# A change to a kernel

A Trainium2 kernel in raw Bass. Each change is traced through the code before it is run; then its result is given, and at the end why.

## The inputs

From the reference program:

~~~python
kernel_name = 'mk_gnn_preln_d2_gnn_r8_dc8ca7'
~~~

The reference program's inputs, by name, type and shape:

~~~text
x: float32 [1250, 768]
src: int32 [20000]
dst: int32 [20000]
edge_type_34: int32 [20000]
L0_gnn_W1: float32 [1024, 768]
L0_gnn_att_src1: float32 [8, 128]
L0_gnn_att_dst1: float32 [8, 128]
L0_gnn_b1: float32 [1024]
L0_gnn_W2: float32 [768, 1024]
L0_gnn_att_src2: float32 [1, 768]
L0_gnn_att_dst2: float32 [1, 768]
L0_gnn_b2: float32 [768]
L1_gnn_W_rel: float32 [34, 768, 768]
L1_gnn_W_root: float32 [768, 768]
L1_gnn_b_rgcn: float32 [768]
L1_gnn_W_gcn: float32 [768, 768]
L1_gnn_b_gcn: float32 [768]
~~~

## The kernel

This version passes the check below. Parts that the changes do not touch are left out, as marked.

~~~python
import concourse.bass as bass
from concourse import mybir
from contextlib import ExitStack
import math
P = 128
NODES = 1250
DIM = 768
EDGES = 20000
HEADS, HEAD_DIM = 8, 128
RELATIONS = 34
NEG_SLOPE = 0.2
SOFTMAX_EPS = 1e-16
# ... lines 13 to 15 left out
NT = -(-NODES // P)
LAST = NODES - (NT - 1) * P
NP = NT * P
KD = DIM // P
HID = HEADS * HEAD_DIM
KH = HID // P
HCOLS = HEAD_DIM + 1
EP, EC = 125, EDGES // 125
REL_TILES = (EDGES - RELATIONS) // P + 1 + RELATIONS
REL_TILES += REL_TILES % 2
REL_ROOM = REL_TILES + NT
RING_E = 12
FIRST = 48
GT = 4
GROUPS = (EDGES - NT) // (GT * P) + 1 + NT
GROUPS += -GROUPS % 4
GROUPS_MIN = -(-EDGES // (GT * P))
HEAVY, HEAVY_ROOM = 4096.0, 8
assert EDGES < HEAVY * HEAVY_ROOM and NT * HEAVY_ROOM <= P
WALK = 16
WALKS = GROUPS * GT // WALK
S_SECOND, W_SECOND, W_PAIRS = 5, 0, 4
DST_TILES = GROUPS * GT
F_SRC, F_DLOC, F_REL, F_DREL, FIELDS = 0, 1, 2, 3, 4
TABLE_COLS = -(-REL_TILES // P)
CC = NP + RELATIONS
def gnn_kernel(nc, x, src, dst, etype, W1, as1, ad1, b1, W2, as2, ad2, b2,
               Wrel, Wroot, brg, Wgcn, bgcn, out):
    f32, bf16, i32, i16 = mybir.dt.float32, mybir.dt.bfloat16, mybir.dt.int32, mybir.dt.int16
    f32r = mybir.dt.float32r
    ALU, ACT, AX = mybir.AluOpType, mybir.ActivationFunctionType, mybir.AxisListType
    ds = bass.ds
    def dram(name, shape, dt=f32):
        return nc.dram_tensor(name, shape, dt, kind="Internal").ap()
    slot_table = dram("slot_table", (NP * RELATIONS, 1), i32)
    uv_rows = dram("uv_rows", (2 * HEADS * NT, P))
    m_rows = dram("m_rows", (2 * HEADS * NT, P))
    m2_rows = dram("m2_rows", (2 * NT, P))
    inv_count = dram("inv_count", (NP * RELATIONS, 1))
# ... lines 55 to 60 stand in the diff
        return v.rearrange("(o n) -> o n", o=1).to_broadcast([P, n])
    begins = {}
    top = ExitStack()
    with top:
        def holder(stack):
            def sb(name, shape, dt=f32):
                tensor = stack.enter_context(nc.sbuf_tensor(name, shape, dt))
                begins[name] = nc.sbuf_base - math.prod(shape[1:]) * (2 if dt in (bf16, i16) else 4)
                return tensor
# ... lines 70 to 73 left out
        def over(name, home, at, shape, dt=f32r):
            return nc.alloc_sbuf_tensor_at(name, shape, dt, offset=begins[home] + 4 * at)
        PS = top.enter_context(nc.psum_tensor("PS", [P, 8, 512], f32))
        PSf = PS[:, :, :].rearrange("p b n -> p (b n)")
        def banks(b, n):
            return PSf[:, b * 512:b * 512 + n]
        iota = keep("iota", [P, P])
        iota16 = keep("iota16", [P, NP], i16)
        pidx = keep("pidx", [P, 1])
# ... lines 83 to 90 left out
        rtab = keep("rtab", [P, REL_ROOM])
        rtab_i = rtab[:, :].bitcast(i32)
# ... lines 93 to 96 left out
        weight_at = keep("weight_at", [P, DST_TILES], i32)
# ... lines 98 to 101 left out
        n_groups = keep("n_groups", [1, 1], i32)
        group_tile = keep("group_tile", [1, GROUPS + 1], i32)
        weight = keep("weight", [P, DST_TILES])
# ... lines 105 to 108 left out
        x2 = region_x[:, :].rearrange("p (j i) -> p j i", i=DIM)
# ... lines 110 to 113 left out
        acc = region_h[:, 0:NT * DIM].rearrange("p (j c) -> p j c", c=DIM)
        s_chain, links = sem("dve_chain"), [0]
        def chain(dve):
            def link(ins):
                links[0] += 1
                ins.then_inc(s_chain, 1)
                dve.wait_ge(s_chain, links[0])
# ... lines 121 to 128 left out
        s_moved, moves = sem("sync_dma_done"), [0]
        def all_moved(sp, n):
            moves[0] += n
            sp.wait_ge(s_moved, 16 * moves[0])
        s_sld = [sem(f"slots_gathered{u}") for u in range(2)]
        s_wload = [sem(f"weights_gathered{u}") for u in range(2)]
        def walk(pool, groups, chunks, table, index, result, done):
            for c in chunks:
                with pool.If(groups > c * (WALK // GT)):
                    if c >= 2:
                        pool.wait_ge(done[c % 2], c // 2 * (16 * WALK))
                    for t in range(c * WALK, (c + 1) * WALK):
                        pool.indirect_dma_start(result[:, t:t + 1], None, table,
                                                bass.IndirectOffsetOnAxis(index[:, t:t + 1], 0)).then_inc(done[c % 2], 16)
        def walk_done(pool, groups, done):
            chunks = pool.snap((groups + (WALK // GT - 1)) // (WALK // GT))
            pool.wait_ge(done[0], pool.snap((chunks + 1) // 2 * (16 * WALK)))
            pool.sem_inc(s_go, 1)
            pool.wait_ge(done[1], pool.snap(chunks // 2 * (16 * WALK)))
            pool.sem_inc(s_go, 1)
# ... lines 149 to 170 left out
        def split_project_pe(pe, pj, source, input_ready, xhi, xlo, whi, wlo):
            def turn(j):
                pe.wait_ge(input_ready[0], input_ready[1](j))
                if j:
                    pe.wait_ge(pj.moved, j)
                for k in range(pj.k):
                    last = nc.tensor.transpose(banks(0, 1024)[:, k * P:(k + 1) * P],
                                               source(j)[:, k * P:(k + 1) * P], ident[:, :])
                last.then_inc(pj.turned, 1)
            turn(0)
            for j in range(NT):
# ... lines 182 to 186 left out
                for k in range(pj.k):
                    for n, (x_, w_) in enumerate(((xhi, whi), (xhi, wlo), (xlo, whi))):
                        at = 0
# ... lines 190 to 206 left out
        CT = holder(counts_life)("CT", [P, NT, NP])
        region_p = holder(counts_life)("region_p", [P, NT * NP])
# ... lines 209 to 213 left out
        with ExitStack() as st:
# ... lines 215 to 238 left out
            before = sb("before", [P, NT])
# ... lines 240 to 269 left out
            UV = ((0, 512), (512, 512), (1024, NP - 1024))
# ... lines 271 to 278 left out
                def _(sp):
                    for n, v in enumerate((src, dst, etype)):
                        sp.dma_start(ids[:EP, n, :], v.rearrange("(p c) -> p c", c=EC)).then_inc(s_ids, 16)
                    sp.dma_start(w1, W1.rearrange("(h c) i -> c h i", c=P)).then_inc(s_w1, 16)
                    sp.dma_start(x_sb[:, 0:NT - 1, :], x[0:(NT - 1) * P, :].rearrange("(j p) i -> p j i", p=P)).then_inc(s_x, 16)
                    sp.wait_ge(s_pad, 1)
                    sp.dma_start(x_sb[:LAST, NT - 1, :], x[(NT - 1) * P:NODES, :]).then_inc(s_x, 16)
                    with nc.allow_non_contiguous_dma(reason="attention vectors as columns"):
                        sp.dma_start(att2[:, :, 0], as2.rearrange("o (k p) -> p (o k)", p=P)).then_inc(s_p2, 16)
                        sp.dma_start(att2[:, :, 1], ad2.rearrange("o (k p) -> p (o k)", p=P)).then_inc(s_p2, 16)
                    sp.wait_ge(s_foldd, 1)
                    sp.dma_start(w2_early, W2.rearrange("(o p) c -> p o c", p=P)).then_inc(s_w2r, 16)
                    sp.wait_ge(s_uvr, 3)
                    sp.dma_start(uv_rows.rearrange("(r j) p -> r (j p)", j=NT), uvT).then_inc(s_moved, 16)
                    all_moved(sp, 1)
                @block.gpsimd
                def _(pool):
                    pool.memset(attc[:, :, :].rearrange("p h c -> p (h c)"), 0.0).then_inc(s_attz, 1)
                    pool.memset(x_sb[:, NT - 1, :], 0.0).then_inc(s_pad, 1)
                    pool.iota(iota16[:, :], [[1, NP]], base=0, channel_multiplier=0).then_inc(s_const, 1)
                    pool.iota(iota[:, :], [[1, P]], base=0, channel_multiplier=0,
                              allow_small_or_imprecise_dtypes=True).then_inc(s_const, 1)
                    pool.iota(pidx[:, :], [[1, 1]], base=0, channel_multiplier=1,
                              allow_small_or_imprecise_dtypes=True).then_inc(s_const, 1)
                    pool.wait_ge(s_attz, 1)
                    diagonal = attc[:, :, :].rearrange("p h c -> p (h c)")
                    with nc.allow_non_contiguous_dma(reason="attention vectors as columns"):
                        pool.dma_start(diagonal[:, 0::2 * HEADS + 2], as1.rearrange("h c -> c h")).then_inc(s_att, 16)
                        pool.dma_start(diagonal[:, 1::2 * HEADS + 2], ad1.rearrange("h c -> c h")).then_inc(s_att, 16)
# ... lines 308 to 312 left out
                    def move(j):
                        act.wait_ge(s_t0, j + 1)
                        nc.scalar.copy(h0T[:, j, :, :].rearrange("p k n -> p (k n)"),
                                       banks(2 * (j % 2), KD * P)).then_inc(s_m0, 1)
# ... lines 317 to 456 left out
                    def turn(j):
                        pe.wait_ge(s_h0, j + 1)
                        if j >= 2:
                            pe.wait_ge(s_m0, j - 1)
                        for k in range(KD):
                            last = nc.tensor.transpose(banks(2 * (j % 2), 1024)[:, k * P:(k + 1) * P],
                                                       x_sb[:, j, k * P:(k + 1) * P], ident[:, :])
                        last.then_inc(s_t0, 1)
# ... lines 465 to 542 left out
        with ExitStack() as st:
            sb = holder(st)
            with ExitStack() as st2:
# ... lines 546 to 559 left out
                with nc.Block() as block:
                    @block.sync
                    def _(sp):
                        sp.wait_ge(s_inv, 1)
                        sp.dma_start(inv_count.rearrange("(j p r) o -> p j (r o)", p=P, r=RELATIONS), inv[:, :, :]).then_inc(s_moved, 16)
                        all_moved(sp, 1)
                    @block.scalar
                    def _(act):
                        groups = act.value_load(n_groups[0:1, 0:1], min_val=0, max_val=GROUPS)
                        with act.Fori(0, GROUPS // 2) as i:
                            with act.If(i * 2 < groups):
                                for g in range(2):
                                    def distances(u):
                                        e = etab[:, ds(i * (2 * GT) + u, 1), :].rearrange("p o f -> p (o f)")
                                        nc.scalar.activation(far_dst[:, u, :], iota[:, :], ACT.Abs,
                                                             bias=e[:, F_DLOC:F_DLOC + 1], scale=-1.0).then_inc(s_far, 1)
# ... lines 576 to 578 left out
                                    for q in range(GT):
# ... lines 580 to 582 left out
                                        nc.scalar.activation(hot_dst[:, g * GT + q, :], far_dst[:, g * GT + q, :], ACT.Relu,
                                                             bias=ones[:, 0:1], scale=-1.0).then_inc(s_hotd, 1)
                        act.wait_ge(s_deg, 1)
                        nc.scalar.activation(deg[:, :], deg[:, :], ACT.Sqrt).then_inc(s_sqrt, 1)
                        for k in range(NT):
                            act.wait_ge(s_cT, k + 1)
                            nc.scalar.copy(CT[:, k, :], banks(3 * (k % 2), NP)).then_inc(s_cTe, 1)
                    @block.vector
                    def _(dve):
# ... lines 592 to 596 left out
                        groups = dve.value_load(n_groups[0:1, 0:1], min_val=0, max_val=GROUPS)
                        def add(n1, used, added, g):
                            at = dve.value_load(group_tile[0:1, ds(n1, 1)], min_val=0, max_val=NT - 1)
# ... lines 600 to 638 left out
                    def _(pe):
# ... lines 640 to 644 left out
                        groups = pe.value_load(n_groups[0:1, 0:1], min_val=0, max_val=GROUPS)
# ... lines 646 to 674 left out
        with ExitStack() as st:
# ... lines 676 to 690 left out
            hn = [part.rearrange("p (j c) -> p j c", c=HEAD_DIM) for part in (
                region_p[:, UPPER + 4 * NP:UPPER + 5 * NP], region_h[:, HA:HA + NP])]
# ... lines 693 to 696 left out
            s_vm = [sem("vm_row0"), sem("vm_row1")]
            s_sub, s_exp, s_mul, s_mm = (sem(n) for n in ("shifted", "exped", "probs", "head_tile_done"))
# ... lines 699 to 704 stand in the diff
                        sp.dma_start(b1c[:, :], b1.rearrange("(k p) -> p k", p=P)).then_inc(s_b1, 16)
                    mr = m_rows.rearrange("(c h j) p -> h c (j p)", c=2, j=NT)
                    halves = m_rows.rearrange("(c f r) p -> f r c p", c=2, f=2)
                    def store_maxima(f):
                        sp.wait_ge(s_rows, f + 1)
                        sp.dma_start(halves[f:f + 1].rearrange("o r c p -> (o r) c p"), m_sb[:, f, :, :]).then_inc(s_moved, 16)
                        all_moved(sp, 1)
# ... lines 712 to 729 left out
                def _(act):
# ... lines 731 to 746 left out
                    def ready(h):
                        act.wait_ge(s_ht, h + 1)
                        nc.scalar.activation(hA[:, :, h, 0:HEAD_DIM], banks(4 * (h % 2), NP).rearrange("p (j c) -> p j c", j=NT),
                                             ACT.Relu, bias=b1c[:, h:h + 1]).then_inc(s_h1, 1)
                    act.wait_ge(s_b1, 16)
                    for h in range(HEADS):
                        for k in range(NT):
                            act.wait_ge(s_sub, h * NT + k + 1)
                            nc.scalar.activation(tt[:, k % SLOTS, 0:NODES], tt[:, k % SLOTS, 0:NODES], ACT.Exp,
                                                 bias=u_neg[:, h, k:k + 1]).then_inc(s_exp, 1)
# ... lines 757 to 763 left out
                def _(dve):
# ... lines 765 to 770 left out
                    def maxima(f):
# ... lines 772 to 779 left out
                        v.scalar_tensor_tensor(shifted[:, 1, hs, :], vd, NEG_SLOPE, mz, ALU.mult, ALU.subtract).then_inc(s_M, 1)
# ... lines 781 to 799 left out
                    for h in range(HEADS):
# ... lines 801 to 810 left out
                        for k in range(NT):
# ... lines 812 to 814 left out
                            v.scalar_tensor_tensor(tt[:, k % SLOTS, 0:NODES], tt[:, k % SLOTS, 0:NODES], BIG, CT[:, k, 0:NODES],
                                                   ALU.min, ALU.mult).then_inc(s_mul, 1)
# ... lines 817 to 820 left out
                def _(pe):
# ... lines 822 to 868 left out
        with ExitStack() as st:
# ... lines 870 to 910 left out
            with nc.Block() as block:
                @block.gpsimd
                def _(pool):
                    groups = pool.value_load(n_groups[0:1, 0:1], min_val=GROUPS_MIN, max_val=GROUPS)
                    pool.wait_ge(s_slots, 16)
                    walk(pool, groups, range(S_SECOND), slot_table, slot_at, slot_of, s_sld)
                @block.sync
                def _(sp):
                    for k in range(KH):
                        sp.dma_start(w2[:, k, :, :], W2[:, k * P:(k + 1) * P].rearrange("(o p) c -> p o c", p=P)).then_inc(s_w2, 16)
                    sp.wait_ge(s_tables, 1)
                    sp.dma_start(slot_table.rearrange("(j p r) o -> p j (r o)", p=P, r=RELATIONS),
                                 pairi[:, 0, :, :]).then_inc(s_slots, 16)
                    fill = msg_dram.rearrange("(t p) o -> t p o", p=P)
                    used = sp.value_load(n_rel_tiles[0:1, 0:1], min_val=1, max_val=REL_TILES)
                    with sp.Fori(0, REL_TILES // 2) as i:
                        with sp.If(i * 2 >= used):
                            for u in range(2):
                                sp.dma_start(fill[ds(i * 2 + u, 1), :, :].rearrange("o p n -> (o p) n"),
                                             CT[:, 0, 0:DIM]).then_inc(s_fill, 16)
                        with sp.If(i * 2 < used):
                            sp.sem_inc(s_fill, 32)
# ... lines 933 to 963 left out
                def _(dve):
# ... lines 965 to 1033 left out
                    v.scalar_tensor_tensor(shifted2[:, 1, :], uv2[:, 1, :], NEG_SLOPE, Mz2[:, :],
                                           ALU.mult, ALU.subtract).then_inc(s_M2, 1)
                    def relations(j):
                        return range(j * RQ, min(RELATIONS, (j + 1) * RQ))
                    def one_hots(j):
# ... lines 1039 to 1042 left out
                        if n:
# ... lines 1044 to 1047 left out
                            v.tensor_tensor(tile_src[:, 0:n, :, :], hot.to_broadcast([P, n, NN, 2]),
                                            src_parts[:, :, :].unsqueeze(1).to_broadcast([P, n, NN, 2]), ALU.mult).then_inc(s_hp, 1)
                    def sources(j):
                        at = [dve.value_load(rel_base[0:1, r:r + 1], min_val=0, max_val=REL_TILES - 1) for r in relations(j)]
# ... lines 1052 to 1066 left out
                def _(pe):
# ... lines 1068 to 1071 left out
                    pieces = [(k, at, w) for k in range(KH) for at, w in spans]
# ... lines 1073 to 1133 left out
        with ExitStack() as st:
# ... lines 1135 to 1139 left out
            work = [(region_p if home == "region_p" else region_h)[:, at:at + 512] for home, at in homes]
            plo = [over(f"plo{u}", home, at, [P, 512]) for u, (home, at) in enumerate(homes)]
            phi = [over(f"phi{u}", home, at + 512, [P, 512]) for u, (home, at) in enumerate(homes)]
            BATCH = ((0, 4), (4, 3), (7, 3))
            UNITS = NT * len(BATCH)
# ... lines 1145 to 1148 left out
            EDGES_AT, ROOT_LAST, PARTS_FROM = 1536, 2304, 3328
            root_lo = over("root_lo", "CT", 0, [P, KD - 1, NP])
            root_hi = over("root_hi", "CT", (KD - 1) * NP, [P, KD - 1, NP])
            root_lo5 = over("root_lo5", "region_h", REST + 2048, [P, DIM])
            root_hi5 = over("root_hi5", "region_p", ROOT_LAST, [P, DIM])
            root_parts = [(CT[:, k, 0:DIM], root_hi[:, k, 0:DIM], root_lo[:, k, 0:DIM]) for k in range(KD - 1)]
            root_parts.append((b2row, root_hi5[:, :], root_lo5[:, :]))
            own = sb("own", [P, 2, KD, P], f32r)
            shared = over("shared", "region_p", 0, [P, 2, KD, P])
# ... lines 1158 to 1166 stand in the diff
                return wparts[:, slot, at:at + n * DIM].rearrange("p o n -> p (o n)")
            wraw = region_h[:, NT * DIM:NT * DIM + KD * DIM].rearrange("p (k o) -> p k o", k=KD)
            gx = [over("edges", "present", 0, [P, DIM], f32)[:, :], region_p[:, EDGES_AT:EDGES_AT + DIM]]
            mo = CT[:, :, :].rearrange("p k d -> p (k d)")[:, 0:2 * DIM].rearrange("p (u c) -> p u c", c=DIM)
            TURNED, PRODUCT = (6, 0), (4, 2)
# ... lines 1172 to 1174 left out
            s_wr = [sem(f"wroot_in{n}") for n in range(KD // 2)]
            wroot = Wroot.rearrange("(k p) o -> p k o", p=P)
            s_tn, s_tm, s_tl, s_mt, s_mo, s_whi, s_wlo = (sem(n) for n in (
                "edges_turned", "edges_hi", "edges_lo", "messages_done", "messages_moved",
                "wrel_hi", "wrel_lo"))
            s_gx = [sem(f"edges_in{u}") for u in range(2)]
            s_ms = [sem(f"messages_stored{u}") for u in range(2)]
            TL = REL_TILES
# ... lines 1183 to 1187 left out
            rstd2 = sb("rstd2", [P, NT])
            nmr2 = sb("nmr2", [P, NT])
            s_x2, s_vh, s_sub2, s_exp2, s_mul2, s_ph, s_pl, s_used2, s_tile2, s_tk2 = (sem(n) for n in (
                "x_again", "values_high", "shifted2", "exped2", "probs2", "probs_high", "probs_split", "unit_used", "tile_done2",
                "tile_taken2"))
            s_mvb, s_lnb, s_hb = (sem(n) for n in ("ln2_stats", "ln2_scale", "h_ready"))
            s_hs = [sem("h_stored0"), sem("h_stored1")]
# ... lines 1195 to 1197 left out
            def finished(n):
                if n >= NT and n % NT == 1:
                    first, count = BATCH[n // NT - 1]
                    return range(first, first + count)
                return ()
            MEASURE, ROOT, ROWS = {}, {}, {}
            for b, (first, count) in enumerate(BATCH[:-1]):
                free = NT * (b + 1) + 1
                ROOT[free + count + 1] = b
                for q in range(count):
                    MEASURE[free + 1 + q] = first + q
                    ROWS[free + count + 2 + q] = first + q, b
            def tiles_of(b):
                return slice(BATCH[b][0], sum(BATCH[b]))
            def order(b):
                return FREE_ORDER if b == len(BATCH) - 1 else range(BATCH[b][1])
            FIRST_TURN, FIRST_MOVE, FIRST_REST = 2 * NT - 2, 2 * NT, 2 * NT + 1
            ROOT_HIGH = {UNITS - 5: (0,), UNITS - 4: (1,), UNITS - 3: (2,), UNITS - 2: (3,), UNITS - 1: (4, 5)}
            ROOT_LOW = {UNITS - 3: 0, UNITS - 2: 1, UNITS - 1: 2}
            with nc.Block() as block:
# ... lines 1218 to 1225 stand in the diff
                    sp.wait_ge(s_pad, 2)
                    sp.dma_start(x2[:, 0:NT - 1, :], x[0:(NT - 1) * P, :].rearrange("(j p) i -> p j i", p=P)).then_inc(s_x2, 16)
# ... lines 1228 to 1233 stand in the diff
                    sp.wait_ge(s_tn, 3)
                    sp.wait_ge(s_mul2, 2 * NT)
                    sp.dma_start(CT[:, 0:2, 0:DIM], wroot[:, 0:2, :]).then_inc(s_wr[0], 16)
                    sp.dma_start(CT[:, 2:4, 0:DIM], wroot[:, 2:4, :]).then_inc(s_wr[1], 16)
                    sp.dma_start(CT[:, 4, 0:DIM], wroot[:, 4, :]).then_inc(s_wr[2], 16)
                    sp.dma_start(b2row, wroot[:, KD - 1, :]).then_inc(s_wr[2], 16)
# ... lines 1240 to 1252 stand in the diff
                        sp.dma_start(wraw[:, :, :], wv[:, ds(r, 1), :, :].rearrange("p o k n -> p (o k) n")).then_inc(s_w, 16)
                    sp.wait_ge(s_w, 16 * RELATIONS)
                @block.gpsimd
# ... lines 1256 to 1288 stand in the diff
                        nc.scalar.copy(vhi[:, k, 0:DIM], hB[:, k, 0:DIM]).then_inc(s_vh, 1)
                    def exponential(n):
                        k, _, w = unit(n)
                        act.wait_ge(s_sub2, n + 1)
                        nc.scalar.activation(work[n % R2][:, 0:w], work[n % R2][:, 0:w], ACT.Exp,
                                             bias=u2n[:, k:k + 1]).then_inc(s_exp2, 1)
# ... lines 1295 to 1298 left out
                    def root(b):
                        act.wait_ge(s_mvb, sum(BATCH[b]))
                        nc.scalar.activation(rstd2[:, tiles_of(b)], mv2[:, tiles_of(b), 1], ACT.Sqrt, bias=eps_ln[:, :]).then_inc(s_sqrt, 1)
                    def rows_out(j, b):
# ... lines 1303 to 1310 stand in the diff
                        act.wait_ge(s_mt, t + (NT + 1))
                        nc.scalar.copy(ghi[u].rearrange("p k n -> p (k n)"), banks(TURNED[u], DIM)).then_inc(s_tm, 1)
# ... lines 1313 to 1317 left out
                        act.wait_ge(s_mo, t + (NT + 3))
                        act.dma_start(mv_[ds(t, 1), :, :].rearrange("o p n -> (o p) n"), mo[:, u, :]).then_inc(s_ms[u], 16)
# ... lines 1320 to 1325 stand in the diff
                        if n + 1 < NT:
                            value_high(n + 1)
                        if n + 1 < UNITS:
# ... lines 1329 to 1331 left out
                        if n == min(ROWS):
                            act.wait_ge(s_cto, 16)
# ... lines 1334 to 1351 stand in the diff
                        with act.If(c * (2 * CHUNK) < tiles):
                            with act.Fori(0, CHUNK) as in_chunk:
                                i = act.snap(c * CHUNK + in_chunk)
                                with act.If(i * 2 < tiles):
                                    for u in range(2):
                                        move(i * 2 + (u + 1), (u + 1) % 2)
                                        nxt = act.value_load(next_rel[0:1, ds(i * 2 + u, 1)], min_val=0, max_val=RELATIONS - 1)
                                        with act.If(nxt > 0):
# ... lines 1360 to 1362 left out
                    stored = act.snap((tiles + 1) // 2)
                    for u in range(2):
                        act.wait_ge(s_ms[u], stored * 16)
                        act.sem_inc(s_go_sp, 1)
                @block.vector
                def _(dve):
# ... lines 1369 to 1375 stand in the diff
                        if n >= R2:
                            dve.wait_ge(s_used2, n - R2 + 1)
                        v.scalar_tensor_tensor(work[n % R2][:, 0:w], row_a[:, cols], u2p[:, k:k + 1], row_b[:, cols],
                                               ALU.add, ALU.max).then_inc(s_sub2, 1)
                    def weigh(n):
                        k, cols, w = unit(n)
                        dve.wait_ge(s_exp2, n + 1)
                        v.scalar_tensor_tensor(work[n % R2][:, 0:w], work[n % R2][:, 0:w], BIG, CT[:, k, cols],
                                               ALU.min, ALU.mult).then_inc(s_mul2, 1)
# ... lines 1385 to 1396 left out
                    def take(j, q, complete):
# ... lines 1398 to 1401 left out
                        v.scalar_tensor_tensor(x2[:, j, :], o[:, 0:DIM], rden2[:, j:j + 1], x2[:, j, :], ALU.mult, ALU.add).then_inc(s_tk2, 1)
                    def take_nth(b, m):
# ... lines 1404 to 1407 left out
                        else:
                            dve.wait_ge(s_used2, NT * (b + 1))
                        take(first + q, q, lambda: None)
                    def measure(j):
                        dve.wait_ge(s_tk2, j + 1 if j < BATCH[-1][0] else NT)
                        for c in range(2):
                            last = v.bn_stats(stats2[:, c, :], x2[:, j, c * 384:(c + 1) * 384])
# ... lines 1415 to 1417 left out
                    def norm(b):
                        cols = tiles_of(b)
                        dve.wait_ge(s_sqrt, b + 3)
                        link(v.reciprocal(rstd2[:, cols], rstd2[:, cols]))
                        v.scalar_tensor_tensor(nmr2[:, cols], mv2[:, cols, 0], -1.0, rstd2[:, cols], ALU.mult, ALU.mult).then_inc(s_lnb, 1)
                    def rest(t, u):
                        dve.wait_ge(s_tm, t + (NT + 1))
                        v.tensor_tensor(glo[u].rearrange("p k n -> p (k n)"), banks(TURNED[u], DIM),
                                        ghi[u].rearrange("p k n -> p (k n)").bitcast(f32), ALU.subtract).then_inc(s_tl, 1)
                    def split(r, slot):
                        for k in range(0, KD, 2):
                            dve.wait_ge(s_whi, r * (KD // 2) + (KD + k // 2 + 1))
# ... lines 1430 to 1435 stand in the diff
                    def root_low(k):
                        dve.wait_ge(s_whi, k + 1)
# ... lines 1438 to 1442 left out
                    for n in range(UNITS):
                        last_free = finished(n)
                        if not last_free and n + 2 < UNITS:
# ... lines 1446 to 1450 left out
                        if last_free:
                            for m in range(BATCH[n // NT - 1][1]):
# ... lines 1453 to 1469 left out
                    take_nth(2, 2)
                    rest(1 - NT, 1)
# ... lines 1472 to 1482 stand in the diff
                        if j == BATCH[2][0]:
                            dve.wait_ge(s_hs[0], 8 * NT)
                            dve.wait_ge(s_hs[1], 8 * NT)
                        halves = acc[:, j, :].rearrange("p (k n) -> p k n", k=2), banks(PRODUCT[j % 2], DIM).rearrange("p (k n) -> p k n", k=2)
                        v.tensor_tensor(*halves, brow, ALU.add).then_inc(s_mo, 1)
                    with dve.Fori(0, TL // 2 // CHUNK) as c:
                        with dve.If(c * (2 * CHUNK) < tiles):
                            with dve.Fori(0, CHUNK) as in_chunk:
                                i = dve.snap(c * CHUNK + in_chunk)
# ... lines 1492 to 1497 stand in the diff
                                        with dve.If(i > 0):
                                            dve.wait_ge(s_ms[u], i * 16)
# ... lines 1500 to 1502 left out
                def _(pe):
                    for s in (s_tn, s_tl, s_mt, s_mo):
                        pe.sem_inc(s, 2)
                    def turn(t, u, piece):
                        pe.wait_ge(s_tl, t + (NT + 1))
                        for k in range(KD):
# ... lines 1509 to 1522 stand in the diff
                        products(t, u, ds(pe.snap((r + 1) % 2), 1))
                    def products(t, u, slot, between=None):
                        pe.wait_ge(s_tl, t + (NT + 3))
# ... lines 1526 to 1540 left out
                    for n in range(UNITS):
                        b, k = n // NT, n % NT
                        pe.wait_ge(s_pl, n + 1)
                        for place, q in enumerate(order(b) if k == NT - 1 else range(BATCH[b][1])):
                            if k == 0 and b:
                                pe.wait_ge(s_tk2, BATCH[b - 1][0] + q + 1)
# ... lines 1547 to 1550 left out
                            if k == NT - 1 and place < BATCH[b][1] - 1:
                                last.then_inc(s_tile2, 1)
                        last.then_inc(s_used2, 1)
# ... lines 1554 to 1559 left out
                        turn_row(1)
                    products(-NT, 0, None, second_row)
                    pe.wait_ge(s_tk2, NT)
# ... lines 1563 to 1579 stand in the diff
        wghi = holder(wgcn_life)("wghi", [P, KD, DIM], f32r)
        wglo = holder(wgcn_life)("wglo", [P, KD, DIM], f32r)
        bgrow = region_h[:, NT * DIM + 2 * NP:NT * DIM + 2 * NP + DIM]
# ... lines 1583 to 1589 left out
        heavy_row = heavy_at[:, 0:1].bitcast(i32)
        s_wg, s_wgh, s_wgl = sem("wgcn_in"), sem("wgcn_high"), sem("wgcn_split")
        with ExitStack() as st:
# ... lines 1593 to 1602 left out
            with nc.Block() as block:
# ... lines 1604 to 1606 left out
                def _(sp):
                    sp.dma_start(wg[:, :, :], Wgcn.rearrange("(k p) o -> p k o", p=P)).then_inc(s_wg, 16)
                    sp.dma_start(bgrow, vector_row(bgcn, DIM)).then_inc(s_biases, 16)
                    for j in range(2):
                        load_counts(sp, j)
                @block.gpsimd
                def _(pool):
                    groups = pairs(pool)
                    for n in range(GROUPS // 2):
                        with pool.If(groups > n * 2):
                            for u in range(RING):
                                t = n * RING + u
                                pool.wait_ge(s_us, t + 1)
                                pool.indirect_dma_start(mg[:, u, :], None, msg_dram,
                                                        bass.IndirectOffsetOnAxis(slot_of[:, t:t + 1], 0)).then_inc(s_mg[u], 16)
                @block.scalar
                def _(act):
                    act.wait_ge(s_wg, 16)
                    split_weights_high(act, wg, wghi, s_wgh)
                @block.vector
                def _(dve):
                    v = nc.vector
                    def add(n1, used, added, g):
                        at = dve.value_load(group_tile[0:1, ds(n1, 1)], min_val=0, max_val=NT - 1)
# ... lines 1631 to 1634 left out
                    def sums(i):
                        with dve.If(i * 2 < groups):
                            for u in range(RING):
                                t = i * RING + u
                                dve.wait_ge(s_us, t + 1)
                                v.tensor_scalar(hotd[:, u, :], iota16[:, 0:P], etab[:, ds(t, 1), F_DLOC], weight[:, ds(t, 1)],
                                                ALU.is_equal, ALU.mult).then_inc(s_hd, 1)
# ... lines 1642 to 1645 left out
                    groups = pairs(dve)
# ... lines 1647 to 1667 left out
                def _(pe):
                    pe.sem_inc(s_us, RING)
                    pe.sem_inc(s_ad, 2)
                    groups = pairs(pe)
# ... lines 1672 to 1689 left out
        with ExitStack() as st:
# ... lines 1691 to 1696 left out
            with ExitStack() as st2:
# ... lines 1698 to 1700 left out
                with nc.Block() as block:
                    @block.scalar
                    def _(act):
                        move_high(act, pj4, cThi, 0)
                        for j in range(NT):
                            if j + 1 < NT:
                                move_high(act, pj4, cThi, j + 1)
                            act.wait_ge(pj4.multiplied, j + 1)
                            nc.scalar.activation(Yhi[:, j, :], banks(2 + 3 * (j % 2), DIM), ACT.Identity,
                                                 scale=dinv[:, j:j + 1]).then_inc(s_yh, 1)
                    @block.vector
                    def _(dve):
                        v = nc.vector
                        dve.wait_ge(s_biases, 48)
                        move_low(dve, pj4, cThi, cTlo, 0)
                        for j in range(NT):
                            if j + 1 < NT:
                                move_low(dve, pj4, cThi, cTlo, j + 1)
                            v.tensor_tensor(x2[:, j, :], x2[:, j, :], bgrow, ALU.add)
                            dve.wait_ge(s_yh, j + 1)
                            v.scalar_tensor_tensor(Ylo[:, j, :], banks(2 + 3 * (j % 2), DIM), dinv[:, j:j + 1],
                                                   Yhi[:, j, :].bitcast(f32), ALU.mult, ALU.subtract).then_inc(pj4.taken, 1)
                    @block.tensor
                    def _(pe):
                        split_project_pe(pe, pj4, lambda j: acc[:, j, :], (s_wgl, lambda j: 1), cThi, cTlo, wghi, wglo)
# ... lines 1726 to 1742 left out
                    def _(sp):
                        for j in range(2, NT):
                            sp.wait_ge(s_ch, rounded(j - 2))
                            load_counts(sp, j)
                            store(sp, j - 2)
                        for j in range(NT - 2, NT):
                            store(sp, j)
                        all_moved(sp, NT)
                    @block.scalar
                    def _(act):
                        for j in range(NT):
                            act.wait_ge(s_self, j + 1)
                            if j >= 2:
                                act.wait_ge(s_fm, j - 1)
                            nc.scalar.copy(chi[:, j % 2, :, :].rearrange("p k d -> p (k d)"),
                                           craw[:, j % 2, :, :].rearrange("p k d -> p (k d)")).then_inc(s_ch, 1)
                            if j == 0:
                                act.wait_ge(s_hvp, 3)
                                nc.scalar.copy(heavy_y, banks(6, DIM)).then_inc(s_ch, 1)
                            if j == 1:
                                act.wait_ge(s_hv, 3)
                                nc.scalar.copy(heavy_hi, heavy_c[:, :]).then_inc(s_ch, 1)
# ... lines 1765 to 1785 left out
                    def _(pool):
                        pool.indirect_dma_start(heavy_c[:, :], None, count_rows,
                                                bass.IndirectOffsetOnAxis(heavy_row, 0)).then_inc(s_hvr, 16)
# ... lines 1789 to 1830 left out
~~~

## The check

Each version is built for the chip and then run in the instruction-level simulator with its race detector on. The run must end, and the outputs must be finite and agree with the reference within bounds. A version can fail by a data race, a semaphore race, a deadlock, NaN or inf, wrong values, a read of memory that it has not written, or a refusal by the build. The simulator fills memory that was never written with NaN and refuses most reads of bytes that still belong to an earlier tile. The race detector takes semaphore waits and drains, with what follows from them, as order. Queue order serves between TensorE's matmuls and transposes, except in the row-tile case below; on another engine it does not order a compute instruction's write after an earlier compute instruction's read, whatever the distance. It also counts as data races, when nothing orders them, two engines on one PSUM bank and 32-partition quadrant, reads included; two matmuls from different row tiles of one tiling mode into one bank and quadrant; and two Pool instructions in which different Q7 cores both read or both write the same 16 partitions, the cores being counted from each operand's start partition. A wait on an engine's compute instruction covers its earlier compute instructions. Most reads of SBUF or PSUM bytes last written under another tensor's name are refused, padding included.

## Change 1, to the kernel above

~~~diff
--- before.py
+++ after.py
@@ -55,6 +55,7 @@
     h_dram = dram("h_dram", (NP, DIM))
     ct_dram = dram("ct_dram", (P, NT * NP))
     msg_dram = dram("msg_dram", (REL_TILES * P, DIM))
+    rtab_rows = dram("rtab_rows", (P, REL_TILES + 2))
     def row_of(rows, r):
         return rows[r * NT:(r + 1) * NT, :].rearrange("(o a) b -> o (a b)", o=1).to_broadcast([P, NP])
     def vector_row(v, n):
@@ -699,6 +700,11 @@
             s_hn, s_den, s_inv1, s_ht, s_h1 = (sem(n) for n in (
                 "head_out", "head_sums", "head_inverse", "head_turned", "head_ready"))
             with nc.Block() as block:
+                @block.gpsimd
+                def _(pool):
+                    groups = pool.value_load(n_groups[0:1, 0:1], min_val=GROUPS_MIN, max_val=GROUPS)
+                    walk(pool, groups, range(WALKS), inv_count, weight_at, weight, s_wload)
+                    walk_done(pool, groups, s_wload)
                 @block.sync
                 def _(sp):
                     with nc.allow_non_contiguous_dma(reason="bias as columns"):
@@ -1158,9 +1164,23 @@
             ghi = [own[:, 0, :, :], shared[:, 0, :, :]]
             glo = [own[:, 1, :, :], shared[:, 1, :, :]]
             brow = CT[:, 0:2, DIM:DIM + DIM // 2]
-            later = [None] * BATCH[1][0] + [CT[:, NT - KD:NT, DIM:DIM + P]] * BATCH[1][1]
-            h_out = [later[j] or CT[:, 0:KD, j * P:(j + 1) * P] for j in range(BATCH[2][0])]
-            h_out += [acc[:, j, :].rearrange("p (k n) -> p k n", n=P) for j in range(BATCH[2][0], NT)]
+            h_out = [CT[:, 4 * (j // 2):4 * (j // 2) + 4, j % 2 * 192:j % 2 * 192 + 192] for j in range(BATCH[1][0])]
+            h_out += [CT[:, 2:NT, DIM:DIM + 96]] * BATCH[1][1]
+            h_out += [CT[:, 2 + q // 2 * 4:6 + q // 2 * 4, DIM + q % 2 * 192:DIM + q % 2 * 192 + 192] for q in range(BATCH[2][1])]
+            h_rows = [CT[:, 0:KD, 384:384 + P]] + [acc[:, j, :].rearrange("p (k n) -> p k n", n=P) for j in range(1, NT)]
+            WRITTEN = ["q0", "n0"] + [f"q{j}" for j in range(1, BATCH[2][0])] + ["n1", "n2", "n3"]
+            WRITTEN += [f"q{j}" for j in range(BATCH[2][0], NT)] + [f"n{j}" for j in range(4, NT)]
+            def written(what, j):
+                return WRITTEN.index(what + str(j)) + 1
+            quarter = sb("quarter", [P, 1])
+            ROWS_IN = REL_TILES + 2
+            QUARTER = DIM // 4
+            row_at = [rtab[:, 0:ROWS_IN], region_p[:, 3072:3072 + ROWS_IN],
+                      CT[:, NT - 1, 1024:1024 + ROWS_IN], region_p[:, 12544:12544 + ROWS_IN]]
+            tables_moved = moves[0] + 17
+            h_quarters = h_dram.rearrange("n (b c) -> (n b) c", b=4)
+            def by_quarter(ap):
+                return ap.rearrange("p (k b c) -> p b k c", b=4, c=32)
             wparts = over("wparts", "CT", 0, [P, 2, NT * NP])
             def part(slot, low, k, n):
                 at = PARTS_FROM + (low * KD + k) * DIM
@@ -1218,8 +1238,8 @@
                 @block.sync
                 def _(sp):
                     def store(j):
-                        sp.wait_ge(s_hb, j + 1)
-                        sp.dma_start(h_dram[j * P:(j + 1) * P, :].rearrange("p (k n) -> p k n", n=P), h_out[j]).then_inc(s_hs[j % 2], 16)
+                        sp.wait_ge(s_hb, written("q", j))
+                        sp.dma_start(h_dram[j * P:(j + 1) * P, :].rearrange("p (q n) -> p q n", q=8 if BATCH[1][0] <= j < BATCH[2][0] else 4), h_out[j]).then_inc(s_hs[j % 2], 16)
                     def stored(n):
                         for u in range(2):
                             sp.wait_ge(s_hs[u], 16 * ((n + 1 - u) // 2))
@@ -1228,6 +1248,8 @@
                     sp.dma_start(x2[:LAST, NT - 1, :], x[(NT - 1) * P:NODES, :]).then_inc(s_x2, 16)
                     sp.dma_start(b2row, vector_row(b2, DIM)).then_inc(s_biases, 16)
                     sp.dma_start(ct_dram, CT[:, :, :].rearrange("p k d -> p (k d)")).then_inc(s_cto, 16)
+                    sp.dma_start(rtab_rows, rtab[:, 0:ROWS_IN]).then_inc(s_moved, 16)
+                    all_moved(sp, 1)
                     for j in range(BATCH[1][0]):
                         store(j)
                     stored(BATCH[1][0])
@@ -1240,13 +1262,14 @@
                     for j in range(BATCH[1][0], BATCH[2][0]):
                         store(j)
                     sp.wait_ge(s_used2, UNITS)
-                    sp.dma_start(acc[:, 1, :], h_dram[P:2 * P, :]).then_inc(s_wr[0], 16)
-                    stored(BATCH[2][0])
-                    sp.dma_start(acc[:, 2:BATCH[2][0], :], h_dram[2 * P:BATCH[2][0] * P, :].rearrange("(j p) c -> p j c", p=P)).then_inc(s_wr[1], 16)
+                    for a in range(4):
+                        for b in range(4):
+                            sp.dma_start(row_at[a][32 * b:32 * b + 32, :], rtab_rows[32 * a:32 * a + 32, :]).then_inc(s_moved, 16)
                     sp.dma_start(brow, vector_row(brg, DIM).rearrange("p (k n) -> p k n", k=2)).then_inc(s_biases, 16)
                     sp.dma_start(wraw[:, :, :], wv[:, 0, :, :]).then_inc(s_w, 16)
                     for j in range(BATCH[2][0], NT):
                         store(j)
+                    all_moved(sp, 16)
                     with sp.Fori(1, RELATIONS) as r:
                         sp.wait_ge(s_wlo, r + KD)
                         sp.sem_inc(s_go_sp, 1)
@@ -1256,33 +1279,21 @@
                 def _(pool):
                     groups = pool.value_load(n_groups[0:1, 0:1], min_val=GROUPS_MIN, max_val=GROUPS)
                     walk(pool, groups, range(S_SECOND, WALKS), slot_table, slot_at, slot_of, s_sld)
-                    walk(pool, groups, range(W_SECOND), inv_count, weight_at, weight, s_wload)
                     walk_done(pool, groups, s_sld)
                     def gather(t):
                         pool.wait_ge(s_tn, NT + 1 + t)
-                        pool.indirect_dma_start(gx[t % 2], None, h_dram,
-                                                bass.IndirectOffsetOnAxis(rtab_i[:, t:t + 1], 0)).then_inc(s_gx[t % 2], 16)
-                    def weights(t0):
-                        c = t0 // WALK
-                        with pool.If(groups > c * (WALK // GT)):
-                            if t0 % WALK == 0 and c >= 2:
-                                pool.wait_ge(s_wload[c % 2], c // 2 * (16 * WALK))
-                            for t in range(t0, t0 + W_PAIRS):
-                                pool.indirect_dma_start(weight[:, t:t + 1], None, inv_count,
-                                                        bass.IndirectOffsetOnAxis(weight_at[:, t:t + 1], 0)).then_inc(s_wload[c % 2], 16)
+                        for a in range(4):
+                            pool.indirect_dma_start(gx[t % 2][:, a * QUARTER:(a + 1) * QUARTER], None, h_quarters,
+                                                    bass.IndirectOffsetOnAxis(row_at[a].bitcast(i32)[:, t:t + 1], 0)).then_inc(s_gx[t % 2], 16)
                     tiles = pairs(pool)
                     for u in range(2):
                         pool.wait_ge(s_hs[u], 8 * NT)
                     gather(0)
-                    at = W_SECOND * WALK
+                    gather(1)
                     for i in range(TL // 2):
                         with pool.If(tiles > i * 2):
-                            gather(i * 2 + 1)
                             gather(i * 2 + 2)
-                        if at < DST_TILES:
-                            weights(at)
-                            at += W_PAIRS
-                    walk_done(pool, groups, s_wload)
+                            gather(i * 2 + 3)
                 @block.scalar
                 def _(act):
                     def value_high(k):
@@ -1303,8 +1314,19 @@
                         act.wait_ge(s_lnb, b + 1)
                         if BATCH[1][0] < j < BATCH[2][0]:
                             act.wait_ge(s_hs[(j - 1) % 2], 16 * ((j + 1) // 2))
-                        nc.scalar.activation(h_out[j], x2[:, j, :].rearrange("p (k n) -> p k n", n=P), ACT.Relu, bias=nmr2[:, j:j + 1],
-                                             scale=rstd2[:, j:j + 1]).then_inc(s_hb, 1)
+                        if j == BATCH[2][0]:
+                            for u in range(2):
+                                act.wait_ge(s_hs[u], 16 * ((j + 1 - u) // 2))
+                        source = by_quarter(x2[:, j, :])
+                        if BATCH[1][0] <= j < BATCH[2][0]:
+                            halves = h_out[j].rearrange("p (b g) n -> p b g n", g=2)
+                            pieces = [(halves[:, :, g, :], source[:, :, 3 * g:3 * g + 3, :]) for g in range(2)]
+                        else:
+                            pieces = [(h_out[j], source)]
+                        for to, of in pieces:
+                            last = nc.scalar.activation(to.rearrange("p b (k c) -> p b k c", c=32), of, ACT.Relu, bias=nmr2[:, j:j + 1],
+                                                        scale=rstd2[:, j:j + 1])
+                        last.then_inc(s_hb, 1)
                     mv_ = msg_dram.rearrange("(t p) o -> t p o", p=P)
                     def move(t, u):
                         act.wait_ge(s_tn, t + (NT + 3))
@@ -1320,6 +1342,9 @@
                     def root_high(k):
                         act.wait_ge(s_wr[k // 2], 16 if k < KD - 2 else 32)
                         nc.scalar.copy(root_parts[k][1], root_parts[k][0]).then_inc(s_whi, 1)
+                    def natural(j):
+                        nc.scalar.activation(h_rows[j], x2[:, j, :].rearrange("p (k n) -> p k n", n=P), ACT.Relu,
+                                             bias=nmr2[:, j:j + 1], scale=rstd2[:, j:j + 1]).then_inc(s_hb, 1)
                     value_high(0)
                     exponential(0)
                     for n in range(UNITS):
@@ -1334,18 +1359,28 @@
                             act.wait_ge(s_fill, 16 * REL_TILES)
                         if n in ROWS:
                             rows_out(*ROWS[n])
+                            if ROWS[n][0] == 0:
+                                natural(0)
                         high(n)
                         for part_k in ROOT_HIGH.get(n, ()):
                             root_high(part_k)
                         if n == FIRST_MOVE:
                             move(-NT, 0)
+                    act.wait_ge(s_used2, UNITS)
+                    for j in range(1, 4):
+                        natural(j)
                     move(1 - NT, 1)
+                    move(2 - NT, 0)
                     root(len(BATCH) - 1)
                     for j in range(BATCH[-1][0], NT):
                         rows_out(j, len(BATCH) - 1)
+                    natural(4)
                     tiles = pairs(act)
                     for j in range(1, NT):
-                        move(j + 1 - NT, (j + 1) % 2)
+                        if j > 1:
+                            move(j + 1 - NT, (j + 1) % 2)
+                        if 1 < j < NT - 3:
+                            natural(j + 3)
                         if j == 1:
                             split(0, slice(1, 2))
                     with act.Fori(0, TL // 2 // CHUNK) as c:
@@ -1369,7 +1404,9 @@
                     v = nc.vector
                     link = chain(dve)
                     v.memset(x2[:, NT - 1, :], 0.0).then_inc(s_pad, 1)
-                    v.tensor_copy(rtab_i, rtab[:, :])
+                    link(v.tensor_scalar(quarter[:, :], pidx[:, :], 32.0, None, ALU.is_ge))
+                    for first_part in (64.0, 96.0):
+                        link(v.scalar_tensor_tensor(quarter[:, :], pidx[:, :], first_part, quarter[:, :], ALU.is_ge, ALU.add))
                     v.tensor_copy(vhi[:, :, DIM:], ones[:, 0:2 * NT].rearrange("p (j c) -> p j c", c=2))
                     def larger(n):
                         k, cols, w = unit(n)
@@ -1430,6 +1467,11 @@
                             last = v.tensor_tensor(part(slot, 1, k, 2), wraw[:, k:k + 2, :].rearrange("p k n -> p (k n)"),
                                                    part(slot, 0, k, 2).bitcast(f32), ALU.subtract)
                         last.then_inc(s_wlo, 1)
+                    def turn(t, n, u):
+                        dve.wait_ge(s_gx[u], n)
+                        dve.wait_ge(s_tl, t + (NT + 1))
+                        v.transpose(banks(TURNED[u], DIM).rearrange("p (k a i) -> p a k i", a=4, i=32),
+                                    gx[u].rearrange("p (a k i) -> p a k i", a=4, i=32)).then_inc(s_tn, 1)
                     def message(t, u):
                         dve.wait_ge(s_mt, t + (NT + 3))
                         v.tensor_copy(mo[:, u, :], banks(PRODUCT[u], DIM)).then_inc(s_mo, 1)
@@ -1472,11 +1514,16 @@
                     for j in range(BATCH[-1][0], NT):
                         measure(j)
                     norm(len(BATCH) - 1)
+                    dve.wait_ge(s_moved, 16 * tables_moved)
+                    for a in range(4):
+                        link(v.tensor_scalar(row_at[a].bitcast(i32), row_at[a], 4.0, quarter[:, 0:1], ALU.mult, ALU.add))
                     tiles = pairs(dve)
                     dve.wait_ge(s_biases, 32)
                     for j in range(NT):
                         if j:
                             rest(j + 1 - NT, (j + 1) % 2)
+                        if j + 2 >= NT:
+                            turn(j + 2 - NT, 64, j % 2)
                         if j == 1:
                             split(0, slice(1, 2))
                         dve.wait_ge(s_mt, j + 3)
@@ -1492,6 +1539,7 @@
                                 with dve.If(i * 2 < tiles):
                                     for u in range(2):
                                         rest(i * 2 + (u + 1), (u + 1) % 2)
+                                        turn(i * 2 + (u + 2), i * 64 + 128, u)
                                         nxt = dve.value_load(next_rel[0:1, ds(i * 2 + u, 1)], min_val=0, max_val=RELATIONS - 1)
                                         with dve.If(nxt > 0):
                                             split(nxt, ds(dve.snap((nxt + 1) % 2), 1))
@@ -1509,14 +1557,8 @@
                             last = nc.tensor.transpose(banks(TURNED[u], DIM)[:, k * P:(k + 1) * P], piece(k), ident[:, :])
                         last.then_inc(s_tn, 1)
                     def turn_row(j):
-                        if j == 0 or j >= BATCH[2][0]:
-                            pe.wait_ge(s_hb, j + 1)
-                        else:
-                            pe.wait_ge(s_wr[0 if j == 1 else 1], 32)
-                        turn(j - NT, j % 2, lambda k: h_out[0][:, k, :] if j == 0 else acc[:, j, k * P:(k + 1) * P])
-                    def turn_edges(t, n, u):
-                        pe.wait_ge(s_gx[u], n)
-                        turn(t, u, lambda k: gx[u][:, k * P:(k + 1) * P])
+                        pe.wait_ge(s_hb, written("n", j))
+                        turn(j - NT, j % 2, lambda k: h_rows[j][:, k, :])
                     def multiply(t, u):
                         r = pe.value_load(tile_rel[0:1, ds(t, 1)], min_val=0, max_val=RELATIONS - 1)
                         pe.wait_ge(s_wlo, r + (KD + 1))
@@ -1563,17 +1605,13 @@
                     for j in range(1, NT):
                         if j < NT - 1:
                             turn_row(j + 1)
-                        else:
-                            turn_edges(0, 16, 0)
                         products(j - NT, j % 2, None)
                     with pe.Fori(0, TL // 2 // CHUNK) as c:
                         with pe.If(c * (2 * CHUNK) < tiles):
                             with pe.Fori(0, CHUNK) as in_chunk:
                                 i = pe.snap(c * CHUNK + in_chunk)
                                 with pe.If(i * 2 < tiles):
-                                    turn_edges(i * 2 + 1, i * 16 + 16, 1)
                                     multiply(i * 2, 0)
-                                    turn_edges(i * 2 + 2, i * 16 + 32, 0)
                                     multiply(i * 2 + 1, 1)
         counts_life.close()
         wgcn_life = ExitStack()
~~~

### Trace

**Step 1, the hunks.** Sizes: NT=10, NP=1280, KD=6, REL_TILES=190, DST_TILES=208, WALKS=13, UNITS=30, ROWS_IN=192.
- New DRAM `rtab_rows` [128,192].
- The attention block gains a Pool walk of `inv_count` through `weight_at` into `weight`, on `s_wload`.
- `h_out` moves into CT slices in quarter order. New: `h_rows`, `WRITTEN`, `quarter`, `row_at`, `h_quarters`.
- SP: stores wait `written("q", j)`, `rtab` goes out and returns by 16 DMAs into `row_at`, and the `acc` reloads go.
- Pool: four gathers per tile, two tiles ahead; the weights walk goes.
- ACT: `rows_out` writes quarters, `natural` writes rows, and `move(2 - NT, 0)` comes earlier.
- DVE: `quarter`, index conversion, and `turn` by `v.transpose` into banks 6-7 or 0-1.
- PE: edge turns go, and `turn_row` waits `s_hb`.

**Step 2, does the transpose give the same matrix?** `turn` puts block (a,k) of `gx` at free place (k,a). With 32×32 blocks in each quadrant, output partition 32b+i at (k,a,p') is input partition 32b+p' at (a,k,i). It should be channel 128k+32b+i of row position 32a+p'. The gather fetches row `4*row + quarter`, with `quarter` = 0,1,2,3 by `is_ge` at 32, 64, 96. `row_at[a]` partitions 32b..32b+31 come from `rtab_rows[32a:32a+32]`. `by_quarter` orders storage as (b,k,c). All indices agree; the largest index, 4·1279+3=5119, is exact in fp32.

**Step 3, the 8×96 form.** For j=4..6, plane 2b+g holds k=3g..3g+2. The store with q=8 lands at b·192+g·96, which is the quarter order. The other rows use [P,4,192] with q=4. ACT shapes are [128,4,3,32] or [128,4,6,32] on both sides.

**Step 4, do the staging slices collide in CT?** Rows 0-3 take planes 0-7, columns 0:384; `h_rows[0]` takes planes 0-5, columns 384:512. ROWS starts at n=17, after batch 0 is weighed and after `act.wait_ge(s_cto, 16)`. Wroot overwrites them after `stored(BATCH[1][0])` and `s_tn` 3, which is PE's 2 plus `turn_row(0)`. Rows 4-6 share columns 768:864, and `rows_out(5)` and `(6)` wait for the previous store. Rows 7-9 reach columns up to 1152, so batch 2 must be weighed: ACT has waited `s_used2` UNITS. The new wait at j=7 is s_hs[0]≥64 and s_hs[1]≥48, exactly stores 0-6. `brow` has planes 0-1 only; rows 7-9 start at plane 2.

**Step 5, are the index tables overwritten?** A wparts slot uses 3328 to 3328+12·768=12544. CT plane 9 column 1024 is 11520+1024=12544, so `row_at[2]` begins at that end; `row_at[3]` likewise in region_p. `row_at[1]` is 3072:3264, after `root_hi5` (2304:3072) and before 3328. The `homes` of the work buffers are left out, but SP waits `s_used2` UNITS before writing. The first `all_moved(sp, 1)` completes the copy out before `rtab` is replaced.

**Step 6, the count on `s_moved`.** `tables_moved = moves[0] + 17`; SP adds 1 and then 16. DVE waits for the full total, so no partial count of several DMAs is trusted. SP issues them before the stores of rows 7-9, so DVE's wait does not depend on those stores.

**Step 7, does Pool read `row_at` before conversion?** `gather(0)` waits `s_tn` 11, the ninth row turn, t=-2. That PE turn waits `s_tl` 9, which needs rest(-4) at DVE j=5, after the linked conversions. The link waits make the conversions complete, so the order is closed. `gather(1)` waits 12.

**Step 8, two engines increment `s_tn`.** At j=8, DVE does rest(-1), which waits `s_tm` 10, hence move(-1), hence `s_tn` 12. Only then comes turn(0), giving 13. PE's increments therefore all precede DVE's, and no wait can be met by the wrong one.

**Step 9, `s_gx` and reuse of `gx`.** Four DMAs give 64. turn(0) and turn(1) wait 64; loop i=0 waits 128 for t=2 and 3; i=1 waits 192. gather(2) waits `s_tn` 13, meaning turn(0) has read `gx[0]`. At a middle i=40, gathers 82 and 83 match turns 82 and 83 at 2688. At i=94, gathers 190 and 191 use columns inside 192. The fill of the last `rtab` columns is left out.

**Step 10, does losing the PE turn remove an order on `ghi`?** Formerly PE's turn(t) followed products(t-2). `move` still has `act.wait_ge(s_mt, t + (NT + 1))`: with the initial 2, t+11 counts products(t-2). `rest` waits that move, so `glo` is also covered. In PSUM, turn(t) waits `s_tl` t+11, so rest(t-2) and its move are done. Products use banks 4-5 and 2-3, away from 6-7 and 0-1.

**Step 11, `s_hb` and progress.** ACT issues q0,n0,q1..q6,n1,n2,n3,q7..q9,n4, then n5..n9 at j=2..6, the same as WRITTEN. PE `turn_row(1)` waits 9 and `turn_row(2)` waits 10, both before ACT's move(-9) and move(-8). Does move(-8) block `root(2)` in a cycle? `turn_row(2)` needs `s_tl` 3, from rest(-10), and PE's earlier work up to `s_tk2` NT; `take_nth(2, 2)` precedes `norm`. No cycle. `turn_row(4)` waits 15, n4, issued before ACT's j loop. `turn_row(9)` needs n9, issued at ACT j=6 after move(-3), which needs only row 7.

**Step 12, is `acc` free for `natural`?** Rows 1-3 are written after `s_used2` UNITS, the same point from which the removed reloads wrote them; later rows follow. DVE overwrites `acc[:, j]` only after product j, hence after PE turned row j.

**Step 13, root semaphores.** The removed reloads took `s_wr[0]` and `s_wr[1]` to 32; only `turn_row` waited 32 there. `root_high` needs 16 for k<4, and `s_wr[2]` still gets two DMAs.

**Step 14, the moved walk.** `inv_count` is stored and awaited in the previous block. Who writes `weight_at`, and when, is left out, as is the place of `s_go`. Chunk c waits c//2·256, and `walk_done` closes both halves before a later block reads `weight`.

**Step 15, legality.** The transpose reads SBUF and writes 4-byte elements to PSUM, which the Trainium skill's PSUM page allows VectorE. Its transpose table lists SBUF as the destination, and the skill does not say whether three free dims are accepted there. Innermost runs are 32, whole blocks. `quarter` adds 4 bytes. The conversion is in place at equal 4-byte positions; scalar 4.0 is immediate and `quarter` is one pointer.

**Step 16, weighing.** No printed line gives a fault. The riskiest access is Pool's gather through `row_at`, closed by `pool.wait_ge(s_tn, NT + 1 + t)` through `s_tl` to the linked conversions. The unseen writer of `weight_at` and the transpose's operand form remain as risks. The forecast is a pass.

Verdict before the run: it passes the check (chance of passing: 77 in 100).

### Result

The version passed the check. It also gave the right result on a Trainium2 chip.

## Why change 1 passed

A near version failed with a data race:

~~~text
RaceCondition: Single-core race (core 0)
WRITE(CT) without proper synchronization with prior op READ(CT) that updates h_stored0 to 64, but this WRITE only waited on h_stored0 >= 48. The prior op is SDMA packets on HWDGE queue of SP (qSPDynamicHW) engines 0,1,2,3,4,5,6,7,8,9,10,11,12,13,14,15 (#116 on engine 0).
Prior Instruction I-6933 :  SP DMACopy wait:S[h_ready]>=8 out=[dt.float32@h_dram_set+589824:[[96, 1024], [1, 1], [1, 96]]] in=[dt.float32@CT_set+3328:[[12800, 128], [1280, 8], [1, 96]]] queue=qSPDynamicHW mode=Copy oob_is_err=True cce_op=AluOpType.bypass single_packet=False ant_dge_precooked=False  update:S[h_stored0]+=16
[cut]
~~~

From that version to this one:

~~~diff
--- before.py
+++ after.py
@@ -1315,4 +1315,7 @@
                         if BATCH[1][0] < j < BATCH[2][0]:
                             act.wait_ge(s_hs[(j - 1) % 2], 16 * ((j + 1) // 2))
+                        if j == BATCH[2][0]:
+                            for u in range(2):
+                                act.wait_ge(s_hs[u], 16 * ((j + 1 - u) // 2))
                         source = by_quarter(x2[:, j, :])
                         if BATCH[1][0] <= j < BATCH[2][0]:
@@ -1467,4 +1470,5 @@
                     def turn(t, n, u):
                         dve.wait_ge(s_gx[u], n)
+                        dve.wait_ge(s_tl, t + (NT + 1))
                         v.transpose(banks(TURNED[u], DIM).rearrange("p (k a i) -> p a k i", a=4, i=32),
                                     gx[u].rearrange("p (a k i) -> p a k i", a=4, i=32)).then_inc(s_tn, 1)
~~~

The easiest place to break is the reuse of CT as staging. Rows 4 to 6 share `CT[:, 2:NT, DIM:DIM + 96]`. Row 7 is the first to use `CT[:, 2 + q // 2 * 4:6 + q // 2 * 4, ...]`: planes 2 to 5, columns 768 to 959, over row 6's bytes in columns 768 to 863. Before the change rows 7 to 9 went to `acc`, so no store stood in their way.

The near version's message names the read exactly: I-6933 waits `h_ready` >= 8, `written("q", 6)`. Its DRAM offset 589824 is 6·128·768, and CT+3328 is plane 2, column 768. It brings `h_stored0` to 64. The write is cut from the message. It is likely row 7's activation, behind only the 48 that `rows_out(5)` had waited for.

This version adds, at `j == BATCH[2][0]`, waits of 64 on `s_hs[0]` and 48 on `s_hs[1]`: stores 0 to 6 all complete. The rule, from the message, is that a compute write must be ordered after the DMA that reads those bytes, here by a wait for the full count of that DMA.

The other added line, `dve.wait_ge(s_tl, t + (NT + 1))`, makes `rest(t-2)` complete before the transpose overwrites its bank. The stated check does not let Vector queue order do that. The version without it was not shown failing there (not run separately).

The trace in hindsight. The forecast was right. Step 4 decided it, with "s_hs[0]≥64 and s_hs[1]≥48, exactly stores 0-6"; step 10 closed the transpose's bank reuse with the `s_tl` wait. 

Step 16 ranked the `row_at` gather as riskiest, while the near run failed at row 7's staging, which step 4 had already closed. The pass, and the chip run, settle step 15's doubt about the three-free-dim Vector transpose into PSUM. They also settle for these inputs step 14's left-out writer of `weight_at`, step 5's left-out `homes` and step 9's left-out `rtab` fill.

To carry over. When a staging slice moves into a buffer that earlier DMA stores still read, compute the overlap in planes and columns and check that the first new write waits for the last such store's full count on each semaphore, not just the count an earlier row waited for.
